# A change to a kernel

A Trainium2 kernel in raw Bass. Each change is traced through the code before it is run; then its result is given, and at the end why.

## The inputs

From the reference program:

~~~python
kernel_name = 'mk_decoder_preln_d1_seqx_r8_d90bc3'
~~~

The reference program's inputs, by name, type and shape:

~~~text
x: float32 [64, 64, 128]
ctx_1024: float32 [64, 64, 128]
L0_attn_W_DQ: float32 [128, 32]
L0_attn_b_DQ: float32 [32]
L0_attn_W_UQ: float32 [32, 1024]
L0_attn_b_UQ: float32 [1024]
L0_attn_W_DKV: float32 [128, 32]
L0_attn_b_DKV: float32 [32]
L0_attn_W_UK: float32 [32, 1024]
L0_attn_b_UK: float32 [1024]
L0_attn_W_UV: float32 [32, 1024]
L0_attn_b_UV: float32 [1024]
L0_attn_W_QR: float32 [32, 256]
L0_attn_b_QR: float32 [256]
L0_attn_W_KR: float32 [128, 32]
L0_attn_b_KR: float32 [32]
L0_attn_W_O: float32 [1024, 128]
L0_attn_b_O: float32 [128]
L0_xattn_Wg: float32 [128, 8]
L0_xattn_bg: float32 [8]
L0_xattn_W1: float32 [8, 128, 512]
L0_xattn_b1: float32 [8, 512]
L0_xattn_W2: float32 [8, 512, 128]
L0_xattn_b2: float32 [8, 128]
L0_ffn_gate_w: float32 [32, 128]
L0_ffn_gate_bias: float32 [32]
L0_ffn_w_gate: float32 [32, 64, 128]
L0_ffn_w_up: float32 [32, 64, 128]
L0_ffn_w_down: float32 [32, 128, 64]
L0_ffn_sh_gate: float32 [128, 128]
L0_ffn_sh_up: float32 [128, 128]
L0_ffn_sh_down: float32 [128, 128]
~~~

## The kernel

This version passes the check below. Parts that the changes do not touch are left out, as marked.

~~~python
import math
from contextlib import ExitStack
import concourse.bass as bass
from concourse import mybir
F32 = mybir.dt.float32
F32R = mybir.dt.float32r
U32 = mybir.dt.uint32
I32 = mybir.dt.int32
ALU = mybir.AluOpType
ACT = mybir.ActivationFunctionType
AX = mybir.AxisListType
ds = bass.ds
P = 128
T, D = 4096, 128
NT = T // P
ST = 512
NS = T // ST
TPS = ST // P
S = 64
SPT = P // S
H, DK, DC, DR = 8, 128, 32, 32
QR = DC + 1
KV = DC + DR
HP = H // 2
KR = S + QR
E1, F1 = 8, 512
# ... lines 27 to 35 left out
NP = 6
FB2 = (0, 1, 4, 5)
SCALE2 = 2.5
EPS = 1e-5
HEAD = dict(xn=((-12, 0), (-11, 1), (-9, 2), (-9, 3)), xT=((-7, 0),), xh=((-6, 0),), xl=((-5, 0),), kv=((-5, 0),),
            cq=((-5, 0),), kvS=((-4, 0),), cqS=((-3, 0),), kvlo=((-3, 0),),
            keys=((-3, 0), (-3, 1), (-2, 2), (-2, 3)), kst=((-2, 0), (-2, 1), (-1, 2), (-1, 3)), v=((0, 0),), vh=((1, 0),))
# ... lines 43 to 49 stand in the diff
            if (n - offset) % TPS == 0 and 0 <= (n - offset) // TPS < NS]
SM_SCALE = 1.0 / math.sqrt(DK + DR)
HUGE = 1e30
LAG1, NB1, RB1, WB, XB, BB = 4, 6, 4, 3, 3, 6
LAG2, RB2, CB2, TB2 = 3, 4, 3, 5
SC = 4
BG = 2
# ... lines 57 to 62 left out
class Chain:
    def __init__(self, eng, sem, per=0):
        self.eng, self.sem, self.per, self.base, self.k = eng, sem, per, 0, 0
    def round(self, j):
        self.base, self.k = j * self.per, 0
    def done(self, ins):
        self.k += 1
        ins.then_inc(self.sem, 1)
        self.eng.wait_ge(self.sem, self.base + self.k)
    def end(self):
        assert self.k == self.per, (self.k, self.per)
def decoder_kernel(nc, x, ctx_in, W_DQ, b_DQ, W_UQ, b_UQ, W_DKV, b_DKV, W_UK, b_UK, W_UV, b_UV, W_QR, b_QR,
# ... lines 75 to 78 left out
    def row(ap):
        return ap.rearrange("(o n) -> o n", o=1)
    def col(ap):
        return ap.rearrange("(n o) -> n o", o=1)
    x_v, out_v, ctx_v = tiles(x), tiles(out), tiles(ctx_in)
# ... lines 84 to 87 left out
    with ExitStack() as stack:
        def allocator(st):
            return lambda name, shape, dt=F32: st.enter_context(nc.sbuf_tensor(name, shape, dt))
        sb = allocator(stack)
# ... lines 92 to 98 stand in the diff
        gbias = sb("gbias", [P, E2])
        ident = sb("ident", [P, P])
        before = sb("before", [P, GR, GR])
        mhalf = sb("mhalf", [P, NT])
        meps = sb("meps", [P, TPS])
# ... lines 104 to 111 left out
        wraw = sb("wraw", [P, WB, 2, F1])
        bcur = sb("bcur", [P, BB, FB + 1])
        with ExitStack() as outer:
            sb = allocator(outer)
# ... lines 116 to 122 stand in the diff
            bkv = sb("bkv", [2 * KV, 1])
            vf = sb("vf", [P, 2, TPS * SPT, 2, DC])
            lgt, pick, pick2 = (sb(n, [P, NT, E1]) for n in ("lgt", "pick", "pick2"))
            pa = sb("pa", [P, E1, NT])
# ... lines 127 to 135 left out
            cmpb = sb("cmpb", [P, NBK, E1])
            nblk, nexc, ninc, nbase = (sb(n, [P, E1]) for n in ("nblk", "nexc", "ninc", "nbase"))
            ebf = sb("ebf", [P, NBK])
            tri = sb("tri", [P, P])
# ... lines 140 to 146 stand in the diff
            hq = a("hq", [P, H, S])
            hk = a("hk", [P, H, DC])
            hkb = a("hkb", [P, H, 1])
            hv = a("hv", [P, H, DC])
            hvb = a("hvb", [P, H, DC])
            wdq_f, wkv_f = a("wdq_f", [P, KR]), a("wkv_f", [P, 2 * KV])
            b1f = a("b1f", [NC1, P])
            gwf = a("gwf", [E2, D])
            bo_row = a("bo_row", [1, D])
# ... lines 156 to 162 stand in the diff
            cq = a("cq", [KR, 2, ST])
            kvS = a("kvS", [2 * KV, 2, ST], F32R)
            ckvD = a("ckvD", [DC, 2, TPS * SPT, 2, S])
            kst = a("kst", [KR, 2, HP, ST])
            smax, ssum, rden = (a(n, [P, NP, H, 1]) for n in ("smax", "ssum", "rden"))
            sm = a("sm", [P, NP, H * S])
            ph = a("ph", [P, H * S])
            uS = a("uS", [P, 2, P])
            st6a = a("st6a", [P, 2, 6])
            mva = a("mva", [P, 8, 2])
# ... lines 173 to 175 left out
        with ExitStack() as st:
# ... lines 177 to 179 left out
            xh, xl = (a(n, [P, 2, ST], F32R) for n in ("xh", "xl"))
# ... lines 181 to 212 left out
        def sem(name):
            return stack.enter_context(nc.semaphore(name))
        s_small, s_heads, s_split = (sem(n) for n in ("small_in", "heads_in", "split_in"))
# ... lines 216 to 222 stand in the diff
        s_w = [sem(f"expert_in{i}") for i in range(WB)]
        s_b = [sem(f"expert_bias_in{i}") for i in range(BB)]
        s_xg = [sem(f"sorted_in{i}") for i in range(XB)]
        s_y = [sem(f"sorted_out{i}") for i in range(2)]
        s_sc = [sem(f"scattered{i}") for i in range(SC)]
# ... lines 228 to 235 stand in the diff
        s_rows, s_rowsS = sem("rows_spread"), sem("rows_read")
        s_hps, s_hq, s_hk, s_hv = (sem(n) for n in ("heads_transposed", "hq", "hk", "hv"))
        s_gps, s_G, s_ops, s_N = (sem(n) for n in ("absorbed", "absorbed_read", "out_absorbed", "out_absorbed_read"))
# ... lines 239 to 245 stand in the diff
        F = {n: sem("f2_" + n) for n in (
            "up gate act rc t dn accS tp x2 cmb1 cmb bst pstat prstd pnb pxn pxT_ps fxh xT fxl lg sc cw c_ps cT "
            "chain").split()}
        s_cs = sem("c_rows_out")
        s_bc = [sem(f"c_broadcast{g}") for g in range(4)]
        s_out = sem("out_done")
        N_SMALL, N_BIAS = 16 * 7, 16 * 6
        N_CONSTS = 9
# ... lines 254 to 266 left out
        block = stack.enter_context(nc.Block())
        @block.sync
        def _(sp):
            def load_x(part):
# ... lines 271 to 293 stand in the diff
            sp.wait_ge(s_eb, 1)
            def load_raw(g):
                if g == NG - 1:
                    for n, sh in enumerate((sh_gate, sh_up, sh_down)):
                        sp.dma_start(f2_raw(g)[:, n, :], sh).then_inc(s_late, 16)
                    return
                w, e = (w_gate, w_up, w_down)[g // 4], slice(g % 4 * 8, g % 4 * 8 + 8)
                if g < 8:
                    dst, src = f2_raw(g), w[e].rearrange("e i h -> (e i) h").rearrange("(j p) h -> p j h", p=P)
                else:
                    dst, src = bcb[:, g, :].rearrange("p (e i) -> p e i", e=8), w[e].rearrange("e h i -> h e i")
                sp.dma_start(dst, src).then_inc(s_late, 16)
            def load_expert(b):
                if b == WB - 1:
                    sp.wait_ge(s_zero, 16)
                if b >= WB:
                    sp.wait_ge(B["w1l"], b - WB + 1)
                    sp.wait_ge(B["w2l"], b - WB + 1)
                if b >= BB:
                    sp.wait_ge(B["yT"], b - BB + 1)
# ... lines 314 to 318 left out
                sp.dma_start(bcur[:, b % BB, :].unsqueeze(1), bT[:, ds(e, 1), :]).then_inc(s_b[b % BB], 16)
            def load_sorted(b):
                if b >= XB:
                    sp.wait_ge(B["xT_ps"], b - XB + 1)
                sp.dma_start(xg[:, b % XB, :, :], xs_v[b]).then_inc(s_xg[b % XB], 16)
            def store_sorted(b):
                sp.wait_ge(B["ysb"], b + 1)
# ... lines 326 to 343 left out
            def store_out(i):
                sp.wait_ge(F["x2"], i + 1)
                sp.dma_start(out_v[:, i * TPS:(i + 1) * TPS, :], x_all[:, i * TPS:(i + 1) * TPS, :]).then_inc(s_out, 16)
            def spread_c(j):
                sp.wait_ge(F["cT"], j + 1)
                sp.dma_start(cs[j], cT[:, :]).then_inc(s_cs, 16)
                sp.wait_ge(s_cs, 16 * (j + 1))
                rows = cs[j].rearrange("(k q) t -> q k t", q=2)
                for g in range(NBG):
                    at = slice(g * BG, (g + 1) * BG)
                    if j >= 1:
                        sp.wait_ge(F["t"], (j - 1) * NC2 + (g + 1) * BG + 1)
                    before_it = j * NBG // 4 + g // 4
                    if before_it >= 1:
                        sp.wait_ge(s_bc[g % 4], 32 * before_it)
                    for q in range(2):
                        sp.dma_start(bcb[q * I2:(q + 1) * I2, at, :],
                                     rows[q:q + 1, at, :].to_broadcast([I2, BG, ST])).then_inc(s_bc[g % 4], 16)
# ... lines 362 to 368 left out
            sp.wait_ge(s_out, 16 * NS)
        @block.gpsimd
        def _(pool):
            ch = Chain(pool, s_pchain)
            def split(high, low, src):
                ch.done(pool.tensor_scalar(high, src, 1.0, 0.0, ALU.mult, ALU.add))
                return pool.tensor_tensor(low, src, high.bitcast(F32), ALU.subtract)
            ch.done(pool.memset(ident[:, :], 0.0))
# ... lines 377 to 382 stand in the diff
            ch.done(pool.memset(wdq_f[:, S + DC:KR], 0.0))
            def rstd1(part):
                pool.wait_ge(s_stat, part + 1)
                t = slice(*PARTS[part])
# ... lines 387 to 392 left out
            pool.memset(ones_r[:, :], 1.0).then_inc(s_consts, 1)
# ... lines 394 to 398 left out
            pool.iota(rev[:, :], pattern=[[-1, E1]], base=E1, channel_multiplier=0,
                      allow_small_or_imprecise_dtypes=True).then_inc(s_consts, 1)
            ch.done(pool.memset(before[:, :, :], 1.0))
            pool.affine_select(out=before[:, :, :], in_=before[:, :, :], compare_op=ALU.is_gt, fill=0.0,
                               base=0, pattern=[[1, GR], [-1, GR]], channel_multiplier=0).then_inc(s_consts, 1)
            pool.iota(thr[:, :], pattern=[[ST, E1]], base=0, channel_multiplier=0,
                      allow_small_or_imprecise_dtypes=True).then_inc(s_consts, 1)
            pool.iota(blk[:, :], pattern=[[1, NBK]], base=0, channel_multiplier=0,
                      allow_small_or_imprecise_dtypes=True).then_inc(s_consts, 1)
            pool.memset(onesM[:, :], 1.0).then_inc(s_consts, 1)
            ch.done(pool.memset(tri[:, :], 1.0))
            pool.affine_select(out=tri[:, :], in_=tri[:, :], compare_op=ALU.is_gt, fill=0.0, base=0,
                               pattern=[[1, P]], channel_multiplier=-1).then_inc(s_consts, 1)
            rstd1(3)
            def normalise_p(n):
                pool.wait_ge(A["rden"], n + 1)
                at = sm[:, n % NP, :].rearrange("p (h t) -> p h t", h=H)
# ... lines 416 to 425 stand in the diff
                if m == 0:
                    pool.wait_ge(s_pos, 1)
                    pool.wait_ge(s_zero, 16)
# ... lines 429 to 441 left out
            def w_high(b, part):
# ... lines 443 to 448 left out
                pool.tensor_scalar((W1h, W2h)[part][:, b % 2, :], wraw[:, b % WB, part, :], 1.0, 0.0, ALU.mult,
                                   ALU.add).then_inc(B[("w1h", "w2h")[part]], 1)
# ... lines 451 to 497 left out
        def _(act):
            def copy(dst, src):
                return act.activation(dst, src, ACT.Copy)
            for dst, b in ((wq_a, b_UQ), (wk_a, b_UK), (wv_a, b_UV)):
                act.dma_start(dst[DC:QR, :, :], b.rearrange("(o h k) -> o h k", o=1, h=H)).then_inc(s_heads, 16)
            wkv_v = wkv_f[:, :].rearrange("p (r k) -> p r k", r=2)
            for dst, src in ((wdq_f[:, 0:DC], W_DQ), (wdq_f[:, S:S + DC], W_DQ),
                             (wkv_v[:, :, 0:DC], W_DKV.unsqueeze(1).to_broadcast([P, 2, DC])),
                             (wkv_v[:, :, DC:KV], W_KR.unsqueeze(1).to_broadcast([P, 2, DR]))):
                act.dma_start(dst, src).then_inc(s_split, 16)
# ... lines 508 to 510 left out
            for dst, src in biases:
                act.dma_start(dst, src).then_inc(s_bias, 16)
            heads = [bank[3 + n][:, 0:H * QR].rearrange("p (h c) -> p h c", h=H) for n in range(3)]
            act.wait_ge(s_hps, 1)
            act.wait_ge(s_consts, 1)
            copy(hq[:, :, 0:QR], heads[0]).then_inc(s_hq, 1)
            act.wait_ge(s_hps, 3)
            act.wait_ge(s_consts, 2)
            copy(hv[:, :, :], heads[2][:, :, 0:DC])
            copy(hvb[:, :, 0:1], heads[2][:, :, DC:QR]).then_inc(s_hv, 1)
            def absorbed():
                act.wait_ge(s_gps, 1)
                copy(GA[:, :, :, :].rearrange("p k j c -> p j k c"),
                     bank[3][:, :].rearrange("p (j k c) -> p j k c", j=2, k=HP)).then_inc(s_G, 1)
                copy(kb[:, :], bank[4][:, 0:HP]).then_inc(s_G, 1)
            def spread_rows():
                act.wait_ge(s_rows, 1)
                copy(bgb[:, :], bank[0][:, 48:48 + E1]).then_inc(s_rowsS, 1)
                copy(gbias[:, :], bank[0][:, 64:64 + E2])
# ... lines 530 to 544 stand in the diff
                at = m * TPS + t
                for part, (first, _) in enumerate(PARTS):
                    if at == first:
                        act.wait_ge(s_rstd1, part + 1)
                ins = act.activation(xn[:, m % 2, t, :], x_all[:, at, :], ACT.Identity, bias=nm1[:, at:at + 1],
                                     scale=mv1[:, at, 1:2])
                if t == TPS - 1:
                    ins.then_inc(A["xn"], 1)
            def head(name, m, part):
# ... lines 554 to 556 left out
                if name == "xh":
                    act.wait_ge(A["xT"], m + 1)
                    if m >= 1:
                        act.wait_ge(A["cq_ps"], m)
                    copy(xnh[:, :], bank[1][:, :]).then_inc(A["xh"], 1)
                if name == "kvS":
                    act.wait_ge(A["kv_ps"], m + 1)
# ... lines 564 to 566 left out
                    act.activation(ckvD[:, q, :, :, :], bank[2][0:DC, :].rearrange("p (b s) -> p b s", s=S).unsqueeze(2)
                                   .to_broadcast([DC, TPS * SPT, 2, S]), ACT.Identity, bias=bkv[0:DC, :])\
                        .then_inc(A["kvh"], 1)
                if name == "cqS":
                    act.wait_ge(A["cq_ps"], m + 1)
                    if m >= 2:
                        act.wait_ge(A["s_ps"], (m - 1) * TPS)
                    act.activation(cq[:, q, :], bank[3][0:KR, :], ACT.Identity, bias=bq[:, :]).then_inc(A["cq"], 1)
                if name == "kst":
                    act.wait_ge(A["k_ps"], m * HP + part + 1)
                    if m >= 2 and part == 0:
                        act.wait_ge(A["s_ps"], (m - 1) * TPS)
                    act.activation(kst[:, q, part, :], bank[2 + part % 2][0:KR, :], ACT.Identity,
                                   bias=kb[0:KR, part:part + 1]).then_inc(A["kst"], 1)
                if name == "vh":
                    act.wait_ge(A["v_ps"], m + 1)
# ... lines 583 to 587 left out
                    for j in range(2):
                        at = slice(j * S, (j + 1) * S)
                        ins = copy(vf[at, q, :, j, :], vp[at, :, :])
                    ins.then_inc(A["vh"], 1)
            def exponent(n):
                act.wait_ge(A["sm"], n + 1)
                at = sm[:, n % NP, :]
                act.activation(at, at, ACT.Exp, scale=SM_SCALE).then_inc(A["exp"], 1)
            def transposed_p(n):
                act.wait_ge(A["pT_ps"], n + 1)
                if n >= 1:
                    act.wait_ge(A["u_ps"], n)
                copy(ph[:, :], bank[6][:, :]).then_inc(A["ph"], 1)
            def values(n):
# ... lines 602 to 604 left out
                copy(uS[:, :, :], bank[7][:, 0:2 * P].rearrange("p (k t) -> p k t", t=P)).then_inc(A["uh"], 1)
            for n in range(-LEAD, NT + TAIL):
                if n == -8:
                    absorbed()
                for step in head_steps(n, ("vh", "kst", "kvS", "cqS", "xh", "xn")):
# ... lines 610 to 624 stand in the diff
                    values(n - LAG["u"])
            def sorted_high(b):
                act.wait_ge(B["xT_ps"], b + 1)
                if b >= 2:
                    act.wait_ge(B["up"], FB * (b - 1))
                copy(xh[:, b % 2, :], bank[6][:, :]).then_inc(B["xh"], 1)
# ... lines 631 to 636 left out
            def y_tokens(b):
# ... lines 638 to 640 left out
                copy(ysb[:, b % 2, :, :].rearrange("p t d -> p (t d)"), bank[7][:, :]).then_inc(B["ysb"], 1)
# ... lines 642 to 715 left out
        def _(dve):
            tt, ts = dve.tensor_tensor, dve.tensor_scalar
# ... lines 718 to 723 left out
            def statistics(first, last):
                for t in range(first, last):
                    ins = dve.bn_stats(st6[:, t, :], x_all[:, t, :])
                ch.done(ins)
                for t in range(first, last):
                    ins = dve.bn_aggr(mv1[:, t, :], st6[:, t, :])
                ch.done(ins)
            def variance_eps(part):
                t = slice(*PARTS[part])
                ts(mv1[:, t, 1], mv1[:, t, 1], EPS, None, ALU.add).then_inc(s_stat, 1)
# ... lines 734 to 738 left out
            dve.wait_ge(s_xin[0], 16)
# ... lines 740 to 744 left out
            dve.tensor_copy(hkb[:, :, :], heads_k[:, :, DC:QR]).then_inc(s_hk, 1)
# ... lines 746 to 749 left out
            dve.wait_ge(s_xin[1], 16)
            statistics(8, 16)
            variance_eps(2)
            def keys_low():
                dve.wait_ge(s_G, 1)
                tt(GB[0:KV, :, :, :].rearrange("p k j c -> p j k c"),
                   bank[3][0:KV, :].rearrange("p (j k c) -> p j k c", j=2, k=HP),
                   GA[0:KV, :, :, :].rearrange("p k j c -> p j k c").bitcast(F32), ALU.subtract).then_inc(s_gb, 1)
            def out_bias():
                dve.wait_ge(s_small, N_SMALL)
# ... lines 760 to 772 stand in the diff
                ch.done(dve.tensor_reduce(top[:, :, :], values, AX.X, ALU.max))
                ch.done(tt(dst[:, :, :], values, top[:, :, :].to_broadcast([P, NT, E1]), ALU.is_equal))
                ch.done(tt(dst[:, :, :], dst[:, :, :], rev_b, ALU.mult))
                ch.done(dve.tensor_reduce(k[:, :, :], dst[:, :, :], AX.X, ALU.max))
                ch.done(tt(dst[:, :, :], dst[:, :, :], k[:, :, :].to_broadcast([P, NT, E1]), ALU.is_equal))
            counts = bank[0][:, NT * E1:2 * NT * E1]
            within = bank[0][:, 0:NT * E1]
            pa_t = pa[:, :, :].rearrange("p e t -> p t e")
# ... lines 781 to 790 stand in the diff
                first_of(pick2, pick2[:, :, :], second, key)
                tt(lgt[:, :, :], pick[:, :, :], pick2[:, :, :], ALU.add).then_inc(s_picked, 1)
                tt(second[:, :, :], second[:, :, :], best[:, :, :], ALU.subtract).then_inc(s_shift, 1)
            def router1_counts():
                dve.wait_ge(s_rank, 1)
                ch.done(dve.tensor_tensor_scan(cum[:, 1:1 + E1 * NT], counts,
                                               lgt[:, :, :].rearrange("p t e -> p (t e)"), 0.0, ALU.add, ALU.bypass))
                tt(pa[:, :, :].rearrange("p e t -> p (e t)"), within, cum[:, 0:E1 * NT], ALU.add).then_inc(s_cnt, 1)
            def router1_bases():
                ends = cum[:, 1:1 + E1 * NT].rearrange("p (e t) -> p e t", e=E1)[:, :, NT - 1]
                starts = cum[:, 0:E1 * NT].rearrange("p (e t) -> p e t", e=E1)[:, :, 0]
                ch.done(tt(ninc[:, :], ends, starts, ALU.subtract))
                ch.done(tt(cmp8[:, :, :], ninc[:, :].unsqueeze(2).to_broadcast([P, E1, E1]),
                           thr[:, :].unsqueeze(1).to_broadcast([P, E1, E1]), ALU.is_gt))
                ch.done(dve.tensor_reduce(nblk[:, :], cmp8[:, :, :], AX.X, ALU.add))
                ch.done(tt(cmp8[:, :, :], nblk[:, :].unsqueeze(1).to_broadcast([P, E1, E1]), before[:, :, :], ALU.mult))
                ch.done(dve.tensor_reduce(nexc[:, :], cmp8[:, :, :], AX.X, ALU.add))
                ch.done(dve.scalar_tensor_tensor(nbase[:, :], nexc[:, :], float(ST), starts, ALU.mult, ALU.subtract))
                dve.wait_ge(s_cnt, 1)
                ch.done(tt(pa[:, :, :], pa[:, :, :], nbase[:, :].unsqueeze(2).to_broadcast([P, E1, NT]), ALU.add))
            def router1_positions():
                for c, chosen in enumerate((pick, pick2)):
                    ch.done(tt(chosen[:, :, :], pa_t, chosen[:, :, :], ALU.mult))
                    ch.done(dve.tensor_reduce(posf[:, :, c:c + 1], chosen[:, :, :], AX.X, ALU.add))
                dve.tensor_copy(posi[:, :, :], posf[:, :, :]).then_inc(s_pos, 1)
            def router1_blocks():
# ... lines 817 to 820 left out
                ch.done(ts(ebf[:, :], ebf[:, :], float(E1 - 1), None, ALU.min))
                dve.tensor_copy(ebi[:, :], ebf[:, :]).then_inc(s_eb, 1)
            def router1_weights():
                dve.wait_ge(s_exp1, 1)
                ch.done(ts(key[:, :, :], second[:, :, :], 1.0, None, ALU.add))
# ... lines 826 to 845 stand in the diff
                    dve.wait_ge(A["xh"], m + 1)
                    tt(xnl[:, :], bank[1][:, :], xnh[:, :].bitcast(F32), ALU.subtract).then_inc(A["xl"], 1)
                if name == "kvlo":
                    dve.wait_ge(A["kvh"], m + 1)
                    at = kvS[KV:2 * KV, q, :]
# ... lines 851 to 858 stand in the diff
            def scaled(m):
                dve.wait_ge(A["rstd"], m // 2 + 1)
                if m >= SC:
                    dve.wait_ge(s_sc[m % SC], 32 * (m // SC))
                ts(xsb[:, m % SC, :], x_all[:, m, :], mva[:, m % 8, 0:1], mva[:, m % 8, 1:2],
                   ALU.subtract, ALU.mult).then_inc(A["xs"], 1)
            def summed(n):
                b = n % NP
                dve.wait_ge(A["exp"], n + 1)
                dve.tensor_reduce(ssum[:, b, :, :], sm[:, b, :].rearrange("p (h t) -> p h t", h=H), AX.X, ALU.add)\
                    .then_inc(A["sum"], 1)
            def maximum(n):
# ... lines 871 to 873 left out
                dve.wait_ge(A["s_ps"], n + 1)
                dve.tensor_reduce(top, banked, AX.X, ALU.max).then_inc(A["max"], 1)
                dve.wait_ge(A["max"], n + 1)
                if n >= NP:
                    dve.wait_ge(A["pT_ps"], n - NP + 1)
                tt(sm[:, b, :].rearrange("p (j k t) -> p j k t", j=2, k=HP), banked, top.to_broadcast([P, 2, HP, S]),
                   ALU.subtract).then_inc(A["sm"], 1)
            for n in range(-LEAD, NT + TAIL):
# ... lines 882 to 890 stand in the diff
                for step in head_steps(n, ("xl", "kvlo")):
                    head(*step)
                if 0 <= u < NT:
# ... lines 894 to 896 left out
                if 0 <= o < NT:
                    dve.wait_ge(A["x1"], o + 1)
                    dve.bn_stats(st6a[:, o % 2, :], x_all[:, o, :]).then_inc(A["bst"], 1)
                if 0 <= u < NT:
                    dve.wait_ge(A["sum"], u + 1)
                    dve.reciprocal(rden[:, u % NP, :, :], ssum[:, u % NP, :, :]).then_inc(A["rden"], 1)
# ... lines 903 to 911 stand in the diff
            def w1_low(b):
                dve.wait_ge(B["w1h"], b + 1)
                tt(W1l[:, b % 2, :], wraw[:, b % WB, 0, :], W1h[:, b % 2, :].bitcast(F32), ALU.subtract)\
# ... lines 915 to 938 left out
            def combine(j, h):
                dve.wait_ge(s_yg[j % 2][h], 64 * (j // 2 + 1))
                for c in range(2):
                    if c == 1:
                        dve.wait_ge(F["cmb1"], 2 * j + h + 1)
                    for t in (2 * h, 2 * h + 1):
                        xr = x_all[:, j * TPS + t, :]
# ... lines 946 to 965 left out
            def low_x(j):
                dve.wait_ge(F["fxh"], j + 1)
                dve.wait_ge(F["xT"], j + 1)
                at = slice((j % 2) * ST, (j % 2 + 1) * ST)
                tt(fxl[:, at], bank[7][:, :], fxh[:, at].bitcast(F32), ALU.subtract).then_inc(F["fxl"], 1)
            def residual(j):
                dve.wait_ge(F["tp"], j + 1)
                xr = x_all[:, j * TPS:(j + 1) * TPS, :]
# ... lines 974 to 1047 left out
        def _(pe):
            mm = pe.matmul
            def transpose(dst, src):
                n = src.shape[0]
                return pe.transpose(dst, src, ident[0:n, 0:n])
# ... lines 1053 to 1072 left out
            def spread_rows():
                pe.wait_ge(s_consts, 3)
                pe.wait_ge(s_small, N_SMALL)
                for at, r in ((64, gbrow), (48, brow)):
                    mm(bank[0][:, at:at + r.shape[1]], ones_r[:, :], r[:, :], start=True, stop=True)
# ... lines 1078 to 1102 stand in the diff
                for h in range(H):
# ... lines 1104 to 1111 stand in the diff
                mm(bank[0][:, NT * E1:2 * NT * E1], onesM[:, :], chosen, start=True, stop=True).then_inc(s_rank, 1)
            def three(dst, wh, wl, xh, xl, start=True, stop=True):
                mm(dst, wh, xh, start=start, stop=False)
                mm(dst, wh, xl, start=False, stop=False)
                return mm(dst, wl, xh, start=False, stop=stop)
            def blocks(ap, b):
                return ap.rearrange("p (c b s) -> p c b s", b=SPT, s=S)[:, :, b, :]
            def head(name, m, part):
                q = m % 2
                if name == "xT":
                    pe.wait_ge(A["xn"], m + 1)
                    if m >= 2:
                        pe.wait_ge(A["vh"], m - 1)
                    for t in range(TPS):
                        ins = transpose(bank[1][:, t * P:(t + 1) * P], xn[:, q, t, :])
                    ins.then_inc(A["xT"], 1)
                if name == "kv":
                    pe.wait_ge(A["xl"], m + 1)
                    if m == 0:
                        pe.wait_ge(s_gsplit, 1)
                    if m >= 1:
                        pe.wait_ge(A["kst"], (m - 1) * HP + 3)
                    three(bank[2][:, :], wkvh[:, :], wkvl[:, :], xnh[:, :], xnl[:, :]).then_inc(A["kv_ps"], 1)
                if name == "cq":
                    if m >= 1:
                        pe.wait_ge(A["kst"], m * HP)
                    three(bank[3][0:KR, :], wdqh[:, :], wdql[:, :], xnh[:, :], xnl[:, :]).then_inc(A["cq_ps"], 1)
                if name == "keys":
                    if part == 0:
                        pe.wait_ge(A["kv"], m + 1)
                        if m == 0:
                            pe.wait_ge(s_gb, 1)
                    if part == 1:
                        pe.wait_ge(A["cq"], m + 1)
                    if part >= 2:
                        pe.wait_ge(A["kst"], m * HP + part - 1)
                    dst = bank[2 + part % 2][0:KR, :]
# ... lines 1149 to 1151 left out
                    ins.then_inc(A["k_ps"], 1)
                if name == "v":
                    pe.wait_ge(A["kvh"], m + 1)
                    pe.wait_ge(A["xl"], min(m + 2, NS))
                    for b in range(TPS * SPT):
                        ins = transpose(bank[1][:, b * DC:(b + 1) * DC],
                                        ckvD[:, q, b, :, :].rearrange("p j s -> p (j s)"))
                    ins.then_inc(A["v_ps"], 1)
# ... lines 1160 to 1179 stand in the diff
                    ins = transpose(bank[6][:, c * P:(c + 1) * P], sm[:, n % NP, c * P:(c + 1) * P])
                ins.then_inc(A["pT_ps"], 1)
            def values(n):
                m, t = n // TPS, n % TPS
                if t == 0:
                    pe.wait_ge(A["vh"], m + 1)
# ... lines 1186 to 1191 stand in the diff
                    for c in range(2):
                        p_c = ph[:, :].rearrange("p (k c b s) -> p k c b s", c=2, b=SPT, s=S)[:, :, c, b, :]
                        ins = mm(blocks(bank[7][c * S:(c + 1) * S, 0:2 * P], b),
                                 vf[:, m % 2, t * SPT + b, :, :].rearrange("p j c -> p (j c)"), p_c,
                                 start=True, stop=True)
                ins.then_inc(A["u_ps"], 1)
            def score(n):
                m, t = n // TPS, n % TPS
                if t == 0:
                    pe.wait_ge(A["kst"], (m + 1) * HP)
                    pe.wait_ge(A["cq"], m + 1)
# ... lines 1203 to 1208 stand in the diff
                    at = slice(t * P + b * S, t * P + (b + 1) * S)
                    for j in range(2):
                        rows = slice(j * S, j * S + QR)
                        ins = mm(score_banks[b * S:(b + 1) * S, j, 0:HP * S].rearrange("p (k t) -> p k t", k=HP),
                                 cq[rows, m % 2, at], kst[rows, m % 2, :, at], start=True, stop=True)
                ins.then_inc(A["s_ps"], 1)
            for n in range(-LEAD, NT + TAIL):
# ... lines 1216 to 1219 left out
                for step in head_steps(n, ("xT", "kv", "cq", "keys", "v")):
                    head(*step)
                if 0 <= n - LAG["u"] < NT:
# ... lines 1223 to 1238 stand in the diff
                    pe.wait_ge(B["xl"], b)
                for t in range(TPS):
                    ins = transpose(bank[6][:, t * P:(t + 1) * P], xg[:, b % XB, t, :])
                ins.then_inc(B["xT_ps"], 1)
            def expert_up(n):
                b, c = n // FB, n % FB
                if c == 0:
                    pe.wait_ge(B["xl"], b + 1)
# ... lines 1247 to 1249 left out
                at = slice(c * P, (c + 1) * P)
                three(gate_bank1(n)[:, :], W1h[:, b % 2, at], W1l[:, b % 2, at], xh[:, b % 2, :], xl[:, b % 2, :])\
                    .then_inc(B["up"], 1)
            def expert_down(n):
# ... lines 1254 to 1259 left out
                at = slice(c * P, (c + 1) * P)
# ... lines 1261 to 1290 left out
            def up_product(i, p):
                n, w = i * NC2 + p, weights_of(p)
                at = slice((i % 2) * ST, (i % 2 + 1) * ST)
# ... lines 1294 to 1380 left out
~~~

## The check

Each version is built for the chip and then run in the instruction-level simulator with its race detector on. The run must end, and the outputs must be finite and agree with the reference within bounds. A version can fail by a data race, a semaphore race, a deadlock, NaN or inf, wrong values, a read of memory that it has not written, or a refusal by the build. The simulator fills memory that was never written with NaN and refuses most reads of bytes that still belong to an earlier tile.

## Change 1, to the kernel above

~~~diff
--- before.py
+++ after.py
@@ -43,7 +43,9 @@
 LAG = dict(exp=1, sum=2, norm=3, pT=4, u=5, out=6, rstd=7, xs=9, scatter=9)
 LEAD = 12
 TAIL = 10
-CTX = (-8, -7, -6, -5, -4, -2, -1, 0)
+NQ = 4
+LB = (0, 4, 0, 0)
+CTX = dict(turn=(-7, -6, -5, -3), copy=(-6, -5, -4, -2), product=(-5, -4, -3, -1), read=(-4, -3, -2, 0), back=(-1, 1))
 PARTS = ((0, 4), (4, 8), (8, 16), (16, 32))
 def head_steps(n, names):
     return [(name, (n - offset) // TPS, part) for name in names for offset, part in HEAD[name]
@@ -92,7 +94,8 @@
         bank = [stack.enter_context(nc.psum_tensor(f"bank{i}", [P, 512], F32)) for i in range(4)]
         score_banks = stack.enter_context(nc.psum_tensor("score_banks", [P, 2, 512], F32))
         bank += [score_banks[:, i, :] for i in range(2)]
-        bank += [stack.enter_context(nc.psum_tensor(f"bank{i}", [P, 512], F32)) for i in range(6, 8)]
+        pair_banks = stack.enter_context(nc.psum_tensor("pair_banks", [P, 2, 512], F32))
+        bank += [pair_banks[:, i, :] for i in range(2)]
         x_all = sb("x_all", [P, NT, D])
         bT = sb("bT", [P, E1, FB + 1])
         gwT = sb("gwT", [P, E2])
@@ -116,7 +119,7 @@
             GA, GB = (sb(n, [P, HP, 2, S], F32R) for n in ("GA", "GB"))
             kb = sb("kb", [P, HP])
             Nov = sb("Nov", [P, 2, D])
-            obz = sb("obz", [P, D])
+            obz, obb = (sb(n, [P, D]) for n in ("obz", "obb"))
             wdqh, wdql = (sb(n, [P, KR], F32R) for n in ("wdqh", "wdql"))
             wkvh, wkvl = (sb(n, [P, 2 * KV], F32R) for n in ("wkvh", "wkvl"))
             bq = sb("bq", [KR, 1])
@@ -140,7 +143,8 @@
             onesM = sb("onesM", [P, P])
             a = sb
             ctxb = a("ctxb", [P, NS, TPS, P])
-            cxT = a("cxT", [P, 2, ST])
+            cxT = a("cxT", [P, 2, 2, ST])
+            lgT = a("lgT", [P, NQ, 2 * P])
             wq_a, wk_a, wv_a = (a(n, [QR, H, DK]) for n in ("wq_a", "wk_a", "wv_a"))
             wqr_a = a("wqr_a", [QR, H, DR])
             wo_a = a("wo_a", [P, H, D])
@@ -156,7 +160,7 @@
             brow, gbrow = a("brow", [1, E1]), a("gbrow", [1, E2])
             bgb = a("bgb", [P, E1])
             ones_r = a("ones_r", [1, P])
-            wg_a = a("wg_a", [P, E1])
+            wg_a = a("wg_a", [P, DC])
             b2r = a("b2r", [E1, D])
             xn = a("xn", [P, 2, TPS, D])
             xnh, xnl = (a(n, [P, ST], F32R) for n in ("xnh", "xnl"))
@@ -216,7 +220,7 @@
         s_rope, s_bias, s_wo = (sem(n) for n in ("rope_in", "head_biases_in", "wo_in"))
         s_xin = [sem(f"x_in{i}") for i in range(3)]
         s_late = sem("f2_weights_in")
-        s_ctx = [sem(f"ctx_in{i}") for i in range(NS)]
+        s_ctx = [sem(f"ctx_in{i}") for i in range(NQ)]
         s_ident, s_consts = sem("ident"), sem("consts")
         s_vzero = sem("values_zeroed")
         s_zsrc, s_zero = sem("zeros_made"), sem("scratch_zeroed")
@@ -228,8 +232,9 @@
         s_yg = [[sem(f"gathered{i}_{h}") for h in range(2)] for i in range(2)]
         s_pchain, s_dchain = sem("pool_chain"), sem("dve_chain")
         s_stat, s_pow, s_rstd1 = sem("ln1_stats"), sem("ln1_pow"), sem("ln1_rstd")
-        s_ctp, s_cxT, s_lg1, s_lgt = (
-            sem(n) for n in ("ctx_transposed", "ctxT", "router1_logits", "router1_logits_read"))
+        s_ctp, s_cxT, s_lg1, s_lgT, s_back, s_lgt = (sem(n) for n in (
+            "ctx_transposed", "ctxT", "router1_logits", "router1_logits_read", "router1_logits_back", "router1_logits_kept"))
+        s_obb, s_obbS = sem("out_bias_spread"), sem("out_bias_read")
         s_shift, s_exp1 = sem("router1_shifted"), sem("router1_exp")
         s_picked, s_rank, s_pos, s_eb = (
             sem(n) for n in ("router1_picked", "router1_ranks", "router1_positions", "block_experts"))
@@ -239,7 +244,7 @@
         s_gsplit, s_gb, s_orow, s_cnt = sem("attn_weights_split"), sem("keys_low"), sem("orow"), sem("counts_read")
         s_f2ps, s_f2h, s_f2l = sem("f2_transposed"), sem("f2_high"), sem("f2_low")
         A = {n: sem("at_" + n) for n in (
-            "xn xb xT xh xl kv_ps kvh kv cq_ps cq k_ps kst v_ps vh s_ps max sm exp sum rden p pT_ps ph "
+            "xn xo xT xh xl kv_ps kvh kv cq_ps cq k_ps kst v_ps vh s_ps max sm exp sum rden p pT_ps ph "
             "u_ps uh o_ps x1 bst mva eps rstd xs").split()}
         B = {n: sem("f1_" + n) for n in (
             "xT_ps xh xl up r hh hl dn yT yt_ps ysb w1h w1l w2h w2l").split()}
@@ -271,23 +276,24 @@
                 t = (slice(0, 8), slice(8, 16), slice(16, NT))[part]
                 sp.dma_start(x_all[:, t, :], x_v[:, t, :]).then_inc(s_xin[part], 16)
             def load_ctx(i):
-                sp.dma_start(ctxb[:, i, :, :], ctx_v[:, i * TPS:(i + 1) * TPS, :]).then_inc(s_ctx[i], 16)
+                sp.dma_start(ctxb[:, i, :, :], ctx_v[:, i * TPS:(i + 1) * TPS, :]).then_inc(s_ctx[i // 2], 16)
             for dst, w in ((wq_a, W_UQ), (wk_a, W_UK), (wv_a, W_UV)):
                 sp.dma_start(dst[0:DC, :, :], w.rearrange("c (h k) -> c h k", h=H)).then_inc(s_heads, 16)
             load_x(0)
             sp.dma_start(wqr_a[0:DC, :, :], W_QR.rearrange("c (h r) -> c h r", h=H)).then_inc(s_rope, 16)
             sp.dma_start(wqr_a[DC:QR, :, :], b_QR.rearrange("(o h r) -> o h r", o=1, h=H)).then_inc(s_rope, 16)
             load_x(1)
-            for dst, src in ((wg_a[:, :], Wg), (brow[:, :], row(bg)), (gbrow[:, :], row(gate_bias)),
+            for i in range(0, 4):
+                load_ctx(i)
+            for dst, src in ((wg_a[:, 0:E1], Wg), (brow[:, :], row(bg)), (gbrow[:, :], row(gate_bias)),
                              (b1f[:, :], b1.rearrange("e (b p) -> (e b) p", p=P)), (gwf[:, :], gate_w),
                              (b2r[:, :], b2), (bo_row[:, :], row(b_O))):
                 sp.dma_start(dst, src).then_inc(s_small, 16)
-            for i in range(0, 5):
-                load_ctx(i)
             load_x(2)
-            for i in range(5, NS):
+            for i in range(4, NS):
                 load_ctx(i)
             sp.dma_start(wo_a[:, :, :], W_O.rearrange("(h k) d -> k h d", h=H)).then_inc(s_wo, 16)
+            sp.wait_ge(s_ctx[NQ - 1], 32)
             sp.wait_ge(s_zsrc, 1)
             sp.dma_start(xs_v.rearrange("b p t d -> p b (t d)"),
                          wraw[:, WB - 1, 0, :].unsqueeze(1).to_broadcast([P, NBK, F1])).then_inc(s_zero, 16)
@@ -377,6 +383,7 @@
             pool.affine_select(out=ident[:, :], in_=ident[:, :], compare_op=ALU.not_equal, fill=1.0, base=0,
                                pattern=[[-1, P]], channel_multiplier=1).then_inc(s_ident, 1)
             pool.memset(hq[:, :, :], 0.0).then_inc(s_consts, 1)
+            pool.memset(wg_a[:, E1:DC], 0.0)
             pool.memset(hvb[:, :, :], 0.0).then_inc(s_consts, 1)
             pool.memset(mhalf[:, :], -0.5)
             pool.memset(wdq_f[:, DC:S], 0.0)
@@ -416,10 +423,8 @@
                 pool.tensor_tensor(at, at, rden[:, n % NP, :, :].to_broadcast([P, H, S]), ALU.mult)\
                     .then_inc(A["p"], 1)
             def rstd_pair(m):
-                pool.wait_ge(A["mva"], m + 1)
+                pool.wait_ge(A["eps"], m // 2 + 1)
                 at = mva[:, (m - 1) % 8:(m - 1) % 8 + 2, 1]
-                pool.tensor_tensor(at, at, meps[:, 0:2], ALU.add).then_inc(A["eps"], 1)
-                pool.wait_ge(A["eps"], m // 2 + 1)
                 pool.tensor_tensor(at, at, mhalf[:, 0:2], ALU.pow).then_inc(A["rstd"], 1)
             def scatter(m):
                 pool.wait_ge(A["xs"], m + 1)
@@ -530,15 +535,21 @@
                 copy(bT[:, :, 0:FB], bank[0][:, 0:NC1].rearrange("p (e c) -> p e c", c=FB))
                 copy(bT[:, :, FB:FB + 1], bank[0][:, 192:192 + E1].unsqueeze(2))
                 copy(gwT[:, :], bank[0][:, 128:128 + E2]).then_inc(s_rowsS, 1)
-            def context(i):
-                act.wait_ge(s_ctp, i + 1)
-                if i >= 2:
-                    act.wait_ge(s_lg1, i - 1)
-                copy(cxT[:, i % 2, :], bank[6 + i % 2][:, :]).then_inc(s_cxT, 1)
+            def context(q):
+                act.wait_ge(s_ctp, q + 1)
+                if q >= 2:
+                    act.wait_ge(s_lg1, q - 1)
+                copy(cxT[:, q % 2, :, :], pair_banks[:, :, :]).then_inc(s_cxT, 1)
+            def logits_out(q):
+                act.wait_ge(s_lg1, q + 1)
+                copy(lgT[:, q, :], bank[LB[q]][:, 0:2 * P]).then_inc(s_lgT, 1)
             def out_absorbed():
                 act.wait_ge(s_ops, 1)
                 copy(Nov[:, :, :], bank[7][:, 0:2 * D].rearrange("p (k d) -> p k d", k=2))
                 copy(obz[:, :], bank[7][:, 2 * D:3 * D]).then_inc(s_N, 1)
+            def out_bias():
+                act.wait_ge(s_obb, 1)
+                copy(obb[:, :], bank[7][:, 3 * D:4 * D]).then_inc(s_obbS, 1)
             def normalise1(m, t):
                 if m >= 2 and t == 0:
                     act.wait_ge(A["xT"], m - 1)
@@ -610,15 +621,19 @@
                     head(*step)
                 if n == -6:
                     spread_rows()
-                if n - 1 in CTX:
-                    context(CTX.index(n - 1))
+                if n in CTX["copy"]:
+                    context(CTX["copy"].index(n))
+                if n in CTX["read"]:
+                    logits_out(CTX["read"].index(n))
                 if n == 3:
                     out_absorbed()
+                if n == 4:
+                    out_bias()
                 if 0 <= n - LAG["pT"] < NT:
                     transposed_p(n - LAG["pT"])
                 if 0 <= n - LAG["exp"] < NT:
                     exponent(n - LAG["exp"])
-                if n == 6:
+                if n == 4:
                     act.wait_ge(s_shift, 1)
                     act.activation(second[:, :, :], second[:, :, :], ACT.Exp).then_inc(s_exp1, 1)
                 if 0 <= n - LAG["u"] < NT:
@@ -760,13 +775,13 @@
                 dve.wait_ge(s_N, 1)
                 tt(obz[0:1, :], obz[0:1, :], bo_row[:, :], ALU.add).then_inc(s_orow, 1)
             def statistics_rest(n):
+                if n == -5:
+                    dve.wait_ge(s_xin[2], 16)
+                if -5 <= n <= -2:
+                    statistics(36 + 4 * n, 40 + 4 * n)
                 if n == -2:
-                    dve.wait_ge(s_xin[2], 16)
-                if -2 <= n <= 1:
-                    statistics(24 + 4 * n, 28 + 4 * n)
-                if n == 1:
                     variance_eps(3)
-                if n == 2:
+                if n == 0:
                     negated_mean1(3)
             rev_b = rev[:, :].unsqueeze(1).to_broadcast([P, NT, E1])
             def first_of(dst, values, top, k):
@@ -781,10 +796,12 @@
             def router1_pick():
                 dve.wait_ge(s_rowsS, 1)
                 dve.wait_ge(s_consts, N_CONSTS)
-                dve.wait_ge(s_lg1, NS)
-                tt(lgt[:, :, :], bank[0][:, 0:NT * E1].rearrange("p (t e) -> p t e", t=NT),
-                   bgb[:, :].unsqueeze(1).to_broadcast([P, NT, E1]), ALU.add).then_inc(s_lgt, 1)
-                dve.wait_ge(s_lgt, 1)
+                for half in range(2):
+                    dve.wait_ge(s_back, half + 1)
+                    t = slice(half * NT // 2, (half + 1) * NT // 2)
+                    tt(lgt[:, t, :], pair_banks[:, half, :].rearrange("p (t c) -> p t c", c=DC)[:, :, 0:E1],
+                       bgb[:, :].unsqueeze(1).to_broadcast([P, NT // 2, E1]), ALU.add).then_inc(s_lgt, 1)
+                dve.wait_ge(s_lgt, 2)
                 first_of(pick, lgt[:, :, :], best, key)
             def router1_pick2():
                 ch.done(dve.scalar_tensor_tensor(pick2[:, :, :], pick[:, :, :], -HUGE, lgt[:, :, :], ALU.mult, ALU.add))
@@ -826,20 +843,27 @@
                 ch.done(dve.reciprocal(wts[:, :, 0:1], key[:, :, :]))
                 ch.done(tt(wts[:, :, 1:2], wts[:, :, 0:1], second[:, :, :], ALU.mult))
             def router1(n):
+                if n == 1:
+                    router1_pick()
+                if n == 2:
+                    router1_pick2()
                 if n == 3:
-                    router1_pick()
+                    out_bias()
+                    router1_counts()
                 if n == 4:
-                    router1_pick2()
+                    router1_bases()
                 if n == 5:
-                    router1_counts()
+                    router1_positions()
                 if n == 6:
-                    router1_bases()
+                    router1_weights()
                 if n == 7:
-                    router1_positions()
-                if n == 8:
-                    router1_weights()
-                if n == 9:
                     router1_blocks()
+            def add_out_bias(m):
+                if m == 0:
+                    dve.wait_ge(s_obbS, 1)
+                dve.wait_ge(A["xn"], m + 1)
+                xr = x_all[:, m * TPS:(m + 1) * TPS, :]
+                tt(xr, xr, obb[:, :].unsqueeze(1).to_broadcast([P, TPS, D]), ALU.add).then_inc(A["xo"], 1)
             def head(name, m, part):
                 q = m % 2
                 if name == "xl":
@@ -851,8 +875,7 @@
                     dve.scalar_tensor_tensor(at, bank[2][KV:2 * KV, :], bkv[KV:2 * KV, :], at.bitcast(F32),
                                              ALU.add, ALU.subtract).then_inc(A["kv"], 1)
             def residual1(n):
-                if n % TPS == 0:
-                    dve.wait_ge(A["xn"], n // TPS + 1)
+                dve.wait_ge(A["xo"], n // TPS + 1)
                 dve.wait_ge(A["o_ps"], n + 1)
                 xr = x_all[:, n, :]
                 tt(xr, xr, bank[0][:, 0:D], ALU.add).then_inc(A["x1"], 1)
@@ -882,9 +905,6 @@
                 if n == -8:
                     keys_low()
                     negated_mean1(2)
-                router1(n)
-                if n == 4:
-                    out_bias()
                 o, u, m = n - LAG["out"], n - LAG["sum"], n - LAG["xs"]
                 if 0 <= o < NT:
                     residual1(o)
@@ -903,9 +923,16 @@
                 if 0 <= o < NT:
                     dve.wait_ge(A["bst"], o + 1)
                     dve.bn_aggr(mva[:, o % 8, :], st6a[:, o % 2, :]).then_inc(A["mva"], 1)
+                    if o % 2 == 1:
+                        dve.wait_ge(A["mva"], o + 1)
+                        at = mva[:, (o - 1) % 8:(o - 1) % 8 + 2, 1]
+                        ts(at, at, EPS, None, ALU.add).then_inc(A["eps"], 1)
                 if 0 <= n < NT:
                     maximum(n)
                 statistics_rest(n)
+                router1(n)
+                if n % TPS == 1 and 5 <= n < NT + 5:
+                    add_out_bias((n - 5) // TPS)
             def sorted_low(b):
                 dve.wait_ge(B["xh"], b + 1)
                 tt(xl[:, b % 2, :], bank[6][:, :], xh[:, b % 2, :].bitcast(F32), ALU.subtract).then_inc(B["xl"], 1)
@@ -1078,25 +1105,41 @@
                 transpose(bank[0][:, 0:NC1], b1f[:, :])
                 transpose(bank[0][:, 192:192 + E1], b2r[:, :])
                 transpose(bank[0][:, 128:128 + E2], gwf[:, :]).then_inc(s_rows, 1)
-            def context(i):
-                pe.wait_ge(s_ctx[i], 16)
-                if i >= 2:
-                    pe.wait_ge(s_cxT, i - 1)
-                for t in range(TPS):
-                    ins = transpose(bank[6 + i % 2][:, t * P:(t + 1) * P], ctxb[:, i, t, :])
+            def context(q):
+                if q >= 1:
+                    pe.wait_ge(s_cxT, q)
+                pe.wait_ge(s_ctx[q], 32)
+                for i in range(2):
+                    for t in range(TPS):
+                        ins = transpose(pair_banks[:, i, t * P:(t + 1) * P], ctxb[:, 2 * q + i, t, :])
                 ins.then_inc(s_ctp, 1)
-            def logits1(i):
-                pe.wait_ge(s_cxT, i + 1)
-                if i == 0:
+            def logits1(q):
+                pe.wait_ge(s_cxT, q + 1)
+                if q == 0:
+                    pe.wait_ge(s_consts, 2)
                     pe.wait_ge(s_rowsS, 2)
-                for t in range(TPS):
-                    at = (i * TPS + t) * E1
-                    ins = mm(bank[0][:, at:at + E1], cxT[:, i % 2, t * P:(t + 1) * P], wg_a[:, :], start=True, stop=True)
+                if q == 1:
+                    pe.wait_ge(s_G, 2)
+                if q == 2:
+                    pe.wait_ge(s_lgT, 1)
+                if q == 3:
+                    pe.wait_ge(s_lgT, 3)
+                for i in range(2):
+                    at = i * P
+                    for t in range(TPS):
+                        ins = mm(bank[LB[q]][t * DC:(t + 1) * DC, at:at + P], wg_a[:, :], cxT[:, q % 2, i, t * P:(t + 1) * P],
+                                 start=True, stop=True)
                 ins.then_inc(s_lg1, 1)
+            def logits_back(half):
+                pe.wait_ge(s_cxT, NQ)
+                pe.wait_ge(s_lgT, 2 * (half + 1))
+                for k in range(TPS):
+                    ins = transpose(pair_banks[:, half, k * P:(k + 1) * P], lgT[:, 2 * half + k // 2, k % 2 * P:(k % 2 + 1) * P])
+                ins.then_inc(s_back, 1)
             def out_absorbed():
                 pe.wait_ge(s_hv, 1)
                 pe.wait_ge(s_wo, 16)
-                pe.wait_ge(s_cxT, NS)
+                pe.wait_ge(s_lgt, 2)
                 for h in range(H):
                     at = slice(h % 4 * DC, (h % 4 + 1) * DC)
                     mm(bank[7][at, h // 4 * D:(h // 4 + 1) * D], hv[:, h, :], wo_a[:, h, :], start=True, stop=True)
@@ -1104,8 +1147,11 @@
                     at = slice(h % 4 * DC, (h % 4 + 1) * DC)
                     ins = mm(bank[7][at, 2 * D:3 * D], hvb[:, h, :], wo_a[:, h, :], start=(h < 4), stop=(h >= 4))
                 ins.then_inc(s_ops, 1)
+            def out_bias():
+                pe.wait_ge(s_consts, N_CONSTS)
+                pe.wait_ge(s_orow, 1)
+                mm(bank[7][:, 3 * D:4 * D], onesM[:, :], obz[:, :], start=True, stop=True).then_inc(s_obb, 1)
             def ranks():
-                pe.wait_ge(s_lgt, 1)
                 pe.wait_ge(s_picked, 1)
                 chosen = lgt[:, :, :].rearrange("p t e -> p e t")
                 mm(bank[0][:, 0:NT * E1], tri[:, :], chosen, start=True, stop=True)
@@ -1160,20 +1206,18 @@
             def output(n):
                 if n == 0:
                     pe.wait_ge(s_cnt, 1)
-                    pe.wait_ge(s_orow, 1)
                 else:
                     pe.wait_ge(A["x1"], n)
                 for c in range(3):
                     mm(bank[0][:, (c + 1) * D:(c + 2) * D], tri[:, :], onesM[:, :], start=True, stop=True)
                 pe.wait_ge(A["uh"], n + 1)
-                mm(bank[0][:, 0:D], onesM[:, :], obz[:, :], start=True, stop=False)
                 for c in range(2):
-                    ins = mm(bank[0][:, 0:D], uS[:, c, :], Nov[:, c, :], start=False, stop=(c == 1))
+                    ins = mm(bank[0][:, 0:D], uS[:, c, :], Nov[:, c, :], start=(c == 0), stop=(c == 1))
                 ins.then_inc(A["o_ps"], 1)
             def transposed_p(n):
                 pe.wait_ge(A["p"], n + 1)
                 if n == 0:
-                    pe.wait_ge(s_cxT, NS)
+                    pe.wait_ge(s_lgt, 1)
                 if n >= 1:
                     pe.wait_ge(A["ph"], n)
                 for c in range(H // 2):
@@ -1186,6 +1230,7 @@
                 pe.wait_ge(A["ph"], n + 1)
                 if n == 0:
                     pe.wait_ge(s_N, 1)
+                    pe.wait_ge(s_obbS, 1)
                 if n >= 1:
                     pe.wait_ge(A["uh"], n)
                 for b in range(SPT):
@@ -1203,6 +1248,7 @@
                 if n == 0:
                     pe.wait_ge(s_G, 2)
                     pe.wait_ge(s_hv, 1)
+                    pe.wait_ge(s_lgT, 2)
                 if n >= 1:
                     pe.wait_ge(A["sm"], n)
                 for b in range(SPT):
@@ -1223,16 +1269,20 @@
                     values(n - LAG["u"])
                 if 0 <= n < NT:
                     score(n)
-                if n - 2 in CTX:
-                    logits1(CTX.index(n - 2))
-                if n in CTX:
-                    context(CTX.index(n))
+                if n in CTX["product"]:
+                    logits1(CTX["product"].index(n))
+                if n in CTX["back"]:
+                    logits_back(CTX["back"].index(n))
+                if n in CTX["turn"]:
+                    context(CTX["turn"].index(n))
                 if n == -7:
                     spread_rows()
                 if n == 2:
                     out_absorbed()
+                if n == 3:
+                    ranks()
                 if n == 4:
-                    ranks()
+                    out_bias()
             def to_features(b):
                 pe.wait_ge(s_xg[b % XB], 16 * (b // XB + 1))
                 if b >= 1:
~~~

### Trace

1. The diff in order:
 - Constants: `NQ`, `LB`, a dict `CTX`.
 - PSUM: banks 6 and 7 become `pair_banks`.
 - SBUF: `obb` and `lgT` are new, `cxT` doubles, `wg_a` goes to 32 columns.
 - Semaphores: `s_ctx` shrinks to 4; `s_lgT`, `s_back`, `s_obb`, `s_obbS` are new; `xb` becomes `xo`.
 - SP: context loads 0 to 3 come earlier, two loads per semaphore, with a wait before the zero fill.
 - Pool: pads `wg_a`; the EPS add leaves `rstd_pair`.
 - ACT: paired context copies, `logits_out`, `out_bias`, earlier exponent.
 - DVE: statistics at n=-5..-2, router from n=1, `add_out_bias`, `xo`, EPS add.
 - PE: transposed logits, `logits_back`, `out_bias`, changed waits on banks 0, 4, 6, 7.

2. Resources. PSUM: four banks, two for `score_banks`, two for `pair_banks`, eight in all. Semaphores: minus 4 from `s_ctx`, plus 4, net 0; `xo` replaces `xb`, and no printed line uses `A["xb"]`. SBUF per partition: `cxT` +4096, `lgT` 4096, `obb` 512, `wg_a` +96, so 8800 bytes more. Several allocations are left out, so the total cannot be formed. `f2_raw` is also left out.

3. Do two DMAs on one `s_ctx` confuse a wait? Contexts 0 and 1 add 32 to `s_ctx[0]`; PE waits `pe.wait_ge(s_ctx[q], 32)`, the full sum of both. The Trainium skill's DMA page warns about partial counts with two DMAs in flight; 32 cannot be met early. SP's wait is also for 32. Its preceding loads wait on nothing, so SP cannot hang there.

4. Who writes `wg_a`? The DMA writes columns 0:8, counted in `s_small`; Pool writes 8:32 without an increment, just before the `hvb` memset that raises `s_consts` to 2. Could that count arrive before the padding lands? The Trainium skill's GPSIMD page gives per-core in-order work and completion over all eight cores, so the later memset's completion covers the earlier one. `logits1(0)` waits `s_consts` 2, and PE waited `N_SMALL` in `spread_rows` at n=-7. Closed.

5. Logits layout. `wg_a` [128,32] against `cxT` [128,128] gives [32,128] at partitions 32t, columns 128i. Four t and two i fill [128,256], just what `copy(lgT[:, q, :], bank[LB[q]][:, 0:2 * P])` reads. Every product is start and stop, so bit clearing in a shared quadrant harms nothing. `logits_back(half)` with k transposes q=2·half+k//2, i=k%2, and puts token tile 4k+t at column 128k+32t+e. DVE's view with c=32 gives local tile 4k+t, plus 16·half: global 8q+4i+t, matching `ctxb[:, 2 * q + i, t, :]`. For q=3, i=1, t=3 it is 31. Correct.

6. Context ring.
 - PE n=-7: context 0 fills both banks. ACT n=-6: copies it, `s_cxT`=1. PE n=-6: context 1 waits for 1.
 - PE n=-5: product 0, then context 2 waits 2, from ACT n=-5, which needs only `s_ctp` 2.
 - ACT n=-4: copy 2 overwrites slot 0 after `s_lg1` 1; PE n=-3: product 2, then context 3 waits 3.
 - ACT n=-2: copy 3 waits `s_ctp` 4 and `s_lg1` 2, both set by then. PE n=-1: product 3.
 No circular wait appears.

7. Banks of the products. q=0 in bank 0 waits `s_rowsS` 2, after ACT read the spread rows. q=1 in bank 4 waits `s_G` 2, after the `kb` read. q=2 waits `s_lgT` 1 and q=3 waits 3, each after the previous bank 0 read (ACT n=-4, n=-2). `score(0)` overwrites bank 4 only after the added `pe.wait_ge(s_lgT, 2)`, met by ACT n=-3. `ranks` lost its `s_lgt` wait; the last bank 0 reader is `logits_out(3)`, and `logits_back(1)` on PE already waited `s_lgT` 4.

8. Banks 6 and 7 afterwards. `logits_back(0)` waits `s_cxT` 4, all copies read. DVE at n=1 reads half 0 after `s_back` 1, half 1 after 2; PE may write bank 7 while DVE reads bank 6, different banks. `out_absorbed` waits `s_lgt` 2 before bank 7. `transposed_p(0)` waits only `s_lgt` 1, yet touches only bank 6, which that first addition read. Closed.

9. Output bias chain. PE n=2 `s_ops`; ACT n=3 copies, `s_N`; DVE n=3 adds `bo_row`, `s_orow`; PE n=4 sums `obz` into bank 7 columns 384:512, `s_obb`; ACT n=4 reads, `s_obbS`; PE n=5 `values(0)` waits `s_obbS`. On DVE n=3 `out_bias` precedes `router1_counts`, but PE's `ranks` at n=3 needs only `s_picked` from DVE n=2. ACT waits on `s_obb` before `transposed_p(0)`; PE's path to `out_bias` at n=4 includes `score(4)`, which needs `sm` 4 from DVE n=3, ahead of the router work. No cycle.

10. Is the bias added once, at a safe time? It left `output`, whose first product now has `start=(c == 0)`. `add_out_bias(m)` runs at n=5, 9, ..., 33 for m=0..7; `residual1(4m)` comes at n=6+4m and waits `xo` m+1: 6 after 5, 34 after 33. It waits `xn` m+1, raised after all four ACT reads of those rows (ACT n=-9+4m). LN1 statistics have read tiles 16 to 31 by n=-2. `obb` is covered by `s_obbS` at m=0. `output(0)` drops `s_orow` but keeps `s_cnt`, the last bank 0 reader.

11. EPS on DVE. At o=1, 3, ..., `dve.wait_ge(A["mva"], o + 1)` covers both `bn_aggr` results; `eps` becomes (o+1)/2. Pool waits m//2+1, 1 for m=1 and 16 for m=31. `scaled(m)` waits `rstd` at n=m+9, while slot m%8 is rewritten at n=m+14. The old Pool read of `mva` is gone together with its wait.

12. Statistics: 36+4n gives 16, 20, 24, 28 for n=-5..-2, with `s_xin[2]` waited first. `variance_eps(3)` follows at n=-2 and `negated_mean1(3)` at n=0, whose body is left out; ACT first needs part 3 at tile 16, n=4. Pool's `rstd1(3)` only waits earlier values.

13. Router: pick at n=1 needs `s_back` 2 from PE n=1, which needs `s_lgT` 4 from ACT n=0. Counts n=3, bases 4, positions 5, weights 6 after `s_exp1` (ACT n=4, `s_shift` from DVE n=2), blocks 7. The order between positions, weights and blocks is kept; `s_eb` merely comes sooner, and it implies through `s_lgt` that `ctxb`, `cxT` and `lgT` have been read.

14. Weighing: no fault followed from a printed line. The riskiest new access is `transposed_p(0)` and `out_absorbed` reusing the pair banks, closed by `pe.wait_ge(s_lgt, 1)` and `pe.wait_ge(s_lgt, 2)`. The residual doubts are the 8800 extra bytes and the unseen `f2_raw`. The forecast is a pass.

Verdict before the run: it passes the check (chance of passing: 82 in 100).

### Result

The version passed the check. It also gave the right result on a Trainium2 chip.

## Why change 1 passed

A near version failed with a data race:

~~~text
PsumBankConflict: PSUM bank conflict (core 0): Activation READ(bank0) and the earlier PE WRITE(bank0) both use PSUM bank 0, partitions 0-31, and nothing orders them: the earlier instruction is PE instruction #116 and engine Activation is only synchronized with PE instructions through #111.
Prior Instruction I-6462 :  PE Matmult out=[dt.float32@bank0_set+384:[[512, 32], [1, 128]]] in=[dt.float32@cxT_set+1536:[[2048, 128], [1, 128]], dt.float32@wg_a_set:[[32, 128], [1, 32]]] start_tensor_calc=True stop_tensor_calc=True tile_size=(128, 32) tile_position=(0, 0) 
[cut]
~~~

From that version to this one:

~~~diff
--- before.py
+++ after.py
@@ -45,4 +45,5 @@
 TAIL = 10
 NQ = 4
+LB = (0, 4, 0, 0)
 CTX = dict(turn=(-7, -6, -5, -3), copy=(-6, -5, -4, -2), product=(-5, -4, -3, -1), read=(-4, -3, -2, 0), back=(-1, 1))
 PARTS = ((0, 4), (4, 8), (8, 16), (16, 32))
@@ -542,5 +543,5 @@
             def logits_out(q):
                 act.wait_ge(s_lg1, q + 1)
-                copy(lgT[:, q, :], bank[0][:, q % 2 * 2 * P:(q % 2 + 1) * 2 * P]).then_inc(s_lgT, 1)
+                copy(lgT[:, q, :], bank[LB[q]][:, 0:2 * P]).then_inc(s_lgT, 1)
             def out_absorbed():
                 act.wait_ge(s_ops, 1)
@@ -1118,10 +1119,14 @@
                     pe.wait_ge(s_consts, 2)
                     pe.wait_ge(s_rowsS, 2)
-                if q >= 2:
-                    pe.wait_ge(s_lgT, q - 1)
+                if q == 1:
+                    pe.wait_ge(s_G, 2)
+                if q == 2:
+                    pe.wait_ge(s_lgT, 1)
+                if q == 3:
+                    pe.wait_ge(s_lgT, 3)
                 for i in range(2):
-                    at = q % 2 * 2 * P + i * P
+                    at = i * P
                     for t in range(TPS):
-                        ins = mm(bank[0][t * DC:(t + 1) * DC, at:at + P], wg_a[:, :], cxT[:, q % 2, i, t * P:(t + 1) * P],
+                        ins = mm(bank[LB[q]][t * DC:(t + 1) * DC, at:at + P], wg_a[:, :], cxT[:, q % 2, i, t * P:(t + 1) * P],
                                  start=True, stop=True)
                 ins.then_inc(s_lg1, 1)
@@ -1244,4 +1249,5 @@
                     pe.wait_ge(s_G, 2)
                     pe.wait_ge(s_hv, 1)
+                    pe.wait_ge(s_lgT, 2)
                 if n >= 1:
                     pe.wait_ge(A["sm"], n)
~~~

The easiest place to break is the bank shared by consecutive logits blocks: PE writes one while ACT copies the previous one to `lgT`. The PSUM skill page and the message give the rule: two engines may not touch one bank and 32-partition quadrant unordered, even at different columns.

The near version kept every block in bank 0, in alternating column halves, and waited `pe.wait_ge(s_lgT, q - 1)` only for `q >= 2`. Its message names a PE write at `bank0_set+384` from `cxT_set+1536`, which decodes to q odd, i=1, t=0, at tile position (0, 0). The Activation read is likely `logits_out(q - 1)` on the other half. Disjoint columns did not help.

Here `LB = (0, 4, 0, 0)` puts block 1 in bank 4, so it can run beside the read of block 0. Block 2 returns to bank 0 after `pe.wait_ge(s_lgT, 1)`, block 3 after `pe.wait_ge(s_lgT, 3)`, that is after block 2 has been read. Entry to bank 4 waits `s_G` 2, after the `kb` copy. `score(0)` takes bank 4 back only after `pe.wait_ge(s_lgT, 2)`. Removing these waits one at a time: not run.

The trace in hindsight. The forecast was right. Step 7 decided it: it checks each bank switch and the `score(0)` wait. One statement is false, in step 11: "The old Pool read of `mva` is gone together with its wait". Pool's `pow` still reads `at`, a slice of `mva`; only the EPS add and the `mva` wait left, and the `eps` wait orders the remaining read after the DVE addition. The other counts recompute, 8800 bytes and the net 0 semaphores among them. Step 14 left the extra bytes and the unseen `f2_raw` open; the build and run show the space fits, and the check found no fault around `f2_raw`. Step 12 rests partly on the left-out body of `negated_mean1`.

To carry over. When matmul output is double-buffered while another engine reads it, check the PSUM bank and quadrant of each block, not its columns. For every return to a bank, find the wait on the last read of it.
